# Startup loads, block-count matmuls and second-layer edge phase: own semaphore for the constants, unrolled counting loop, VectorE work split into a front and a back part

A Trainium2 kernel in raw Bass, reviewed for correctness before it was run.

## The reference

~~~python
import numpy as np
import jax
import jax.numpy as jnp
def _softmax(x, axis=-1):
    return jax.nn.softmax(x, axis=axis)
def _gelu(x):
    return jax.nn.gelu(x, approximate=True)
def _silu(x):
    return jax.nn.silu(x)
def _sigmoid(x):
    return jax.nn.sigmoid(x)
def _layernorm(x, axis=-1, eps=1e-05):
    m = jnp.mean(x, axis=axis, keepdims=True)
    v = jnp.var(x, axis=axis, keepdims=True)
    return (x - m) / jnp.sqrt(v + eps)
def _scatter_add(tgt, idx, src, axis=0):
    return tgt.at[idx].add(src)
def _segment_sum(src, seg, n):
    return jax.ops.segment_sum(src, seg, n)
kernel_name = 'mk_gnn_preln_d2_gnn_r32_6b7f76'
def setup_inputs(seed: int=0):
    np.random.seed(seed)
    _w = jnp.asarray
    def _rec_inputs():
        import jax
        import jax.numpy as jnp
        _gk = jax.random.key(seed)
        x = -0.000202 + 1 * jax.random.normal(jax.random.fold_in(_gk, 1), (50000, 128), jnp.float32)
        src = jax.random.randint(jax.random.fold_in(_gk, 2), (50000,), 0, 50000, jnp.int32)
        dst = jax.random.randint(jax.random.fold_in(_gk, 3), (50000,), 0, 50000, jnp.int32)
        _o = jnp.argsort(dst, stable=True)
        src = src[_o]
        dst = dst[_o]
        edge_weight = jax.random.uniform(jax.random.fold_in(_gk, 13), (50000,), jnp.float32, 0.0, 5)
        return (x, src, dst, edge_weight)
    x, src, dst, edge_weight = _rec_inputs()
    def _L0_gnn_setup():
        import jax, jax.numpy as jnp
        import numpy as np
        N_NODES = 50000
        N_EDGES = 50000
        CHANNELS = 128
        EXPANSION = 50
        CUTOFF = 5.0
        LOG2 = 0.6931471805599453
        def shifted_softplus(x):
            return jax.nn.softplus(x) - LOG2
        def gaussian_smearing(r, cutoff=CUTOFF, n=EXPANSION):
            centers = jnp.linspace(0.0, cutoff, n, dtype=r.dtype)
            delta = centers[1] - centers[0]
            coef = 1.0 / (2.0 * delta * delta)
            d = r[:, None] - centers[None, :]
            return jnp.exp(-coef * d * d)
        key = jax.random.key(seed)
        ks = jax.random.split(key, 12)
        C, F = (CHANNELS, EXPANSION)
        def lin(k, fan_in, shape):
            bound = 1.0 / np.sqrt(fan_in)
            return jax.random.uniform(k, shape, jnp.float32, -bound, bound)
        return {'features': jax.random.normal(ks[0], (N_NODES, C), jnp.float32), 'edge_distances': jax.random.uniform(ks[1], (N_EDGES,), jnp.float32) * CUTOFF, 'W_lin': lin(ks[2], C, (C, C)), 'Wf1': lin(ks[3], F, (F, C)), 'bf1': lin(ks[4], F, (C,)), 'Wf2': lin(ks[5], C, (C, C)), 'bf2': lin(ks[6], C, (C,)), 'Wm1': lin(ks[7], C, (C, C)), 'bm1': lin(ks[8], C, (C,)), 'Wm2': lin(ks[9], C, (C, C)), 'bm2': lin(ks[10], C, (C,)), 'senders': jax.random.randint(ks[11], (N_EDGES,), 0, N_NODES, jnp.int32), 'receivers': jax.random.randint(jax.random.fold_in(key, 99), (N_EDGES,), 0, N_NODES, jnp.int32)}
    _L0_gnn_all = _L0_gnn_setup()
    _L0_gnn_in = {k: v for k, v in _L0_gnn_all.items() if k in ('W_lin', 'Wf1', 'bf1', 'Wf2', 'bf2', 'Wm1', 'bm1', 'Wm2', 'bm2')}
    del _L0_gnn_all
    def _L1_gnn_setup():
        import jax, jax.numpy as jnp
        import numpy as np
        N = 10000
        E = 20000
        D_IN = 128
        D_OUT = 128
        key = jax.random.key(seed)
        k1, k2, k3, k4, k5, k6 = jax.random.split(key, 6)
        x = jax.random.normal(k1, (N, D_IN), dtype=jnp.float32)
        edge_index = jax.random.randint(k2, (2, E), 0, N, dtype=jnp.int64)
        s = 1.0 / np.sqrt(D_IN)
        W_self = jax.random.uniform(k3, (D_OUT, D_IN), jnp.float32, -s, s)
        b_self = jax.random.uniform(k4, (D_OUT,), jnp.float32, -s, s)
        W_neigh = jax.random.uniform(k5, (D_OUT, D_IN), jnp.float32, -s, s)
        b_neigh = jax.random.uniform(k6, (D_OUT,), jnp.float32, -s, s)
        return {'x': x, 'edge_index': edge_index, 'W_self': W_self, 'b_self': b_self, 'W_neigh': W_neigh, 'b_neigh': b_neigh}
    _L1_gnn_all = _L1_gnn_setup()
    _L1_gnn_in = {k: v for k, v in _L1_gnn_all.items() if k in ('W_self', 'b_self', 'W_neigh', 'b_neigh')}
    del _L1_gnn_all
    return {'x': x, 'src': src, 'dst': dst, 'edge_weight': edge_weight, 'L0_gnn_W_lin': _L0_gnn_in['W_lin'], 'L0_gnn_Wf1': _L0_gnn_in['Wf1'], 'L0_gnn_bf1': _L0_gnn_in['bf1'], 'L0_gnn_Wf2': _L0_gnn_in['Wf2'], 'L0_gnn_bf2': _L0_gnn_in['bf2'], 'L0_gnn_Wm1': _L0_gnn_in['Wm1'], 'L0_gnn_bm1': _L0_gnn_in['bm1'], 'L0_gnn_Wm2': _L0_gnn_in['Wm2'], 'L0_gnn_bm2': _L0_gnn_in['bm2'], 'L1_gnn_W_self': _L1_gnn_in['W_self'], 'L1_gnn_b_self': _L1_gnn_in['b_self'], 'L1_gnn_W_neigh': _L1_gnn_in['W_neigh'], 'L1_gnn_b_neigh': _L1_gnn_in['b_neigh']}
def reference(x, src, dst, edge_weight, L0_gnn_W_lin, L0_gnn_Wf1, L0_gnn_bf1, L0_gnn_Wf2, L0_gnn_bf2, L0_gnn_Wm1, L0_gnn_bm1, L0_gnn_Wm2, L0_gnn_bm2, L1_gnn_W_self, L1_gnn_b_self, L1_gnn_W_neigh, L1_gnn_b_neigh):
    import jax
    import jax.numpy as jnp
    def _L0_gnn_ref(features, edge_distances, W_lin, Wf1, bf1, Wf2, bf2, Wm1, bm1, Wm2, bm2, senders, receivers):
        import jax, jax.numpy as jnp
        import numpy as np
        N_NODES = 50000
        N_EDGES = 50000
        CHANNELS = 128
        EXPANSION = 50
        CUTOFF = 5.0
        LOG2 = 0.6931471805599453
        def shifted_softplus(x):
            return jax.nn.softplus(x) - LOG2
        def gaussian_smearing(r, cutoff=CUTOFF, n=EXPANSION):
            centers = jnp.linspace(0.0, cutoff, n, dtype=r.dtype)
            delta = centers[1] - centers[0]
            coef = 1.0 / (2.0 * delta * delta)
            d = r[:, None] - centers[None, :]
            return jnp.exp(-coef * d * d)
        h = features @ W_lin.T
        basis = gaussian_smearing(edge_distances)
        ef = shifted_softplus(basis @ Wf1 + bf1) @ Wf2 + bf2
        messages = h[senders] * ef
        agg = jax.ops.segment_sum(messages, receivers, num_segments=N_NODES)
        return shifted_softplus(agg @ Wm1 + bm1) @ Wm2 + bm2
    def _L1_gnn_ref(x, edge_index, W_self, b_self, W_neigh, b_neigh):
        import jax, jax.numpy as jnp
        import numpy as np
        N = 10000
        E = 20000
        D_IN = 128
        D_OUT = 128
        row, col = (edge_index[0], edge_index[1])
        n = x.shape[0]
        out = x @ W_self.T + b_self
        neigh = x[col] @ W_neigh.T + b_neigh
        agg = jax.ops.segment_sum(neigh, row, num_segments=n)
        count = jax.ops.segment_sum(jnp.ones((row.shape[0],), dtype=x.dtype), row, num_segments=n)
        count = jnp.clip(count, 1.0, None)[:, None]
        return out + agg / count
    edge_index = jnp.stack([src, dst])
    h = jnp.maximum(_layernorm(x, axis=-1), 0.0)
    x = x + _L0_gnn_ref(h, edge_weight, L0_gnn_W_lin, L0_gnn_Wf1, L0_gnn_bf1, L0_gnn_Wf2, L0_gnn_bf2, L0_gnn_Wm1, L0_gnn_bm1, L0_gnn_Wm2, L0_gnn_bm2, src, dst)
    h = jnp.maximum(_layernorm(x, axis=-1), 0.0)
    x = x + _L1_gnn_ref(h, edge_index, L1_gnn_W_self, L1_gnn_b_self, L1_gnn_W_neigh, L1_gnn_b_neigh)
    return x
_drawn_inputs = setup_inputs
def setup_inputs(seed=0):
    import zlib
    import numpy as np
    out = dict(_drawn_inputs(seed))
    spreads = {}
    factors = {'edge_weight': 8.0,
     'L0_gnn_W_lin': 8.0,
     'L0_gnn_Wf1': 8.0,
     'L0_gnn_bf1': 8.0,
     'L0_gnn_Wf2': 8.0,
     'L0_gnn_bf2': 8.0,
     'L0_gnn_Wm1': 8.0,
     'L0_gnn_bm1': 26.36,
     'L0_gnn_Wm2': 3.598,
     'L0_gnn_bm2': 29.482,
     'L1_gnn_W_self': 5.229,
     'L1_gnn_b_self': 41.759,
     'L1_gnn_W_neigh': 6.449,
     'L1_gnn_b_neigh': 45.873}
    for name, (base, spread) in spreads.items():
        noise = np.random.default_rng([zlib.crc32(name.encode()), seed]).standard_normal(out[name].shape)
        drawn = base * np.exp(spread * noise) if base else spread * noise
        out[name] = jnp.asarray(drawn.astype(out[name].dtype))
    for name, factor in factors.items():
        out[name] = (out[name] * factor).astype(out[name].dtype)
    return out
~~~

## The kernel before

This version passed the check below.

Parts that the change does not touch are left out, as marked.

~~~python
from contextlib import ExitStack
import numpy as np
import concourse.bass as bass
from concourse import mybir
N_ROWS = 50000
C = 128
P = 128
QT = 4
QROWS = QT * P
QUADS = -(-N_ROWS // QROWS)
ROWS = QUADS * QROWS
TABLE_ROWS = ROWS + P
CHAINS = 2
W2 = 132
BASIS = 50
BASIS_AT = (0, 64)
TILES = QUADS * QT
SPAN = 2 * P
MW = C + 1
AHEAD = 2
LAG = 12
HI, LO = -(-ROWS // 4096), 32
ZEROS = 4096
TOP = 40.0
LOG2 = 0.6931471805599453
LN_EPS = 1e-5
def over_quads(eng, step):
# ... lines 28 to 33 left out
    step(QUADS - 1, 1)
def wait_used(eng, used, q, back):
    if isinstance(q, int) and q < back:
        return
    eng.wait_ge(used, q - back + 1)
def hold(eng, passed):
    eng.sem_inc(passed, 1)
# ... lines 41 to 46 left out
def over_steps(eng, step):
# ... lines 48 to 56 left out
    for s in range(first + 4 * loops, QUADS + LAG):
        peeled(s)
def exists(q):
    return not isinstance(q, int) or q < QUADS
def gnn_kernel(nc, ins, out_dram):
    f32, i32, bf16 = mybir.dt.float32, mybir.dt.int32, mybir.dt.bfloat16
    ALU = mybir.AluOpType
    ACT = mybir.ActivationFunctionType
    AX = mybir.AxisListType
    with ExitStack() as ctx:
        def sb(name, shape, dt=f32):
            return ctx.enter_context(nc.sbuf_tensor(name, shape, dt))
        def sem(name):
            return ctx.enter_context(nc.semaphore(name))
        def dram(name, shape):
            return nc.dram_tensor(name, shape, f32, kind="Internal").ap()
# ... lines 73 to 143 left out
        bank = [ctx.enter_context(nc.psum_tensor(f"bank{k}", [P, 512], f32)) for k in range(8)]
        phase = [sem(f"phase{k}_done") for k in range(5)]
        msg_dram = dram("msg_table", [ROWS + SPAN, MW])
        off_dram = nc.dram_tensor("block_starts", [HI * LO], i32, kind="Internal").ap()
# ... lines 148 to 153 left out
        firsts = sb("firsts", [P, TILES])
        first_row = sb("first_row", [1, TILES], i32)
        start_row = sb("start_row", [1, HI * LO], i32)
        flag = sb("flag", [1, 1], i32)
        bias3 = sb("bias3", [P, 3, QROWS], bf16)
        ones3 = sb("ones3", [P, P], bf16)
        efs, clampu, ln_out, neu, nlu, distance = efb, absu, lu, posu, msg, junk[:].rearrange("p t c -> p (t c)")
        nxn = comb1[:, 0, :, :]
        iota4 = sb("iota4", [P, QROWS])
        weights += [(consts, "consts"), (qbase, "qbase"), (iota4, "iota4")]
        bf1_top, bf1_low, bm1_top, bm1_low = (cols[:, k:k + 1] for k in (5, 6, 7, 8))
        top, eps, minus_one = (cols[:, k:k + 1] for k in (9, 10, 11))
        srcs = sb("srcs", [P, 2, QT], i32)
        src_cols = sb("src_cols", [P, TILES], i32)
        dst_cols = sb("dst_cols", [P, TILES], i32)
        src_f = sb("src_f", [P, TILES])
        dst_f = sb("dst_f", [P, TILES])
        weights += [(src_cols, "src_cols"), (dst_cols, "dst_cols")]
        msgw = sb("msgw", [P, 2, QT, MW])
# ... lines 173 to 188 left out
        def s4(name):
            return ctx.enter_context(nc.semaphore("n2_" + name))
# ... lines 191 to 200 left out
        with ExitStack() as sems:
            def s0(name):
                return ctx.enter_context(nc.semaphore("s0_" + name))
            cur = sems.enter_context(nc.sbuf_tensor("cur", [P, TILES], i32))
            nxt = sems.enter_context(nc.sbuf_tensor("nxt", [P, TILES], i32))
            ends = sems.enter_context(nc.sbuf_tensor("ends", [P, 2, TILES], i32))
            curf = sems.enter_context(nc.sbuf_tensor("curf", [P, TILES], f32))
            nxtf = sems.enter_context(nc.sbuf_tensor("nxtf", [P, TILES], f32))
            lastf = sems.enter_context(nc.sbuf_tensor("lastf", [P, TILES], f32))
            bad = sems.enter_context(nc.sbuf_tensor("bad", [P, TILES], f32))
            hi_lo = sems.enter_context(nc.sbuf_tensor("hi_lo", [P, 2, TILES], i32))
            hi_lof = sems.enter_context(nc.sbuf_tensor("hi_lof", [P, 2, TILES], f32))
            hot_hi = sems.enter_context(nc.sbuf_tensor("hot_hi", [P, TILES, HI], bf16))
            hot_lo = sems.enter_context(nc.sbuf_tensor("hot_lo", [P, TILES, LO], bf16))
            by4 = sems.enter_context(nc.sbuf_tensor("by4", [P, 4 * HI], f32))
            count_cols = sems.enter_context(nc.sbuf_tensor("count_cols", [P, 4, HI], f32))
            per_hi = sems.enter_context(nc.sbuf_tensor("per_hi", [P, LO], f32))
            too_many = sems.enter_context(nc.sbuf_tensor("too_many", [HI, 2, LO], f32))
            starts = sems.enter_context(nc.sbuf_tensor("starts", [HI, LO], i32))
            violations = sems.enter_context(nc.sbuf_tensor("violations", [P, 4], f32))
            violated = sems.enter_context(nc.sbuf_tensor("violated", [P, 1], f32))
            part = sems.enter_context(nc.sbuf_tensor("part", [P, 9, C], f32))
            partb = sems.enter_context(nc.sbuf_tensor("partb", [P, 9, C], bf16))
            dst_loaded, hots_ready, counted4, by4_ready = s0("dst_loaded"), s0("hots_ready"), s0("counted4"), s0("by4_ready")
            sums_ready, per_hi_ready, starts_summed, starts_ready = s0("sums_ready"), s0("per_hi_ready"), s0("starts_summed"), s0("starts_ready")
            violated_ready, total_ready, flag_ready = s0("violated_ready"), s0("total_ready"), s0("flag_ready")
            starts_out, starts_in, pads_set, chain = s0("starts_out"), s0("starts_in"), s0("pads_set"), s0("chain")
            block = sems.enter_context(nc.Block())
            @block.sync
            def _(sp):
                for t, a in ((cur[:], ins["dst_flat"][0:ROWS].rearrange("(p t) -> p t", p=P)),
                             (nxt[:], ins["dst_flat"][1:ROWS + 1].rearrange("(p t) -> p t", p=P)),
                             (ends[:, 0, :], ins["tile_first"].partition_broadcast(P)),
                             (ends[:, 1, :], ins["tile_last"].partition_broadcast(P)),
                             (first_row[0:1, :], ins["tile_first"].unsqueeze(0))):
                    sp.dma_start(t, a).then_inc(dst_loaded, 16)
                for t, name in weights:
                    sp.dma_start(t[:], ins[name]).then_inc(weights_loaded, 16)
                for t, name in rows:
                    sp.dma_start(t[:], ins[name].partition_broadcast(P)).then_inc(weights_loaded, 16)
                sp.wait_ge(zeros_set, 1)
                sp.dma_start(msg_dram[ROWS:ROWS + SPAN, :].rearrange("(p w) c -> p (w c)", p=P), zeros[:, 0:2 * MW]).then_inc(pads_set, 16)
                sp.dma_start(h1_dram[ROWS:ROWS + SPAN, :].rearrange("(p w) c -> p (w c)", p=P), zeros[:, 0:2 * C]).then_inc(pads_set, 16)
                sp.wait_ge(starts_ready, 1)
                sp.dma_start(off_dram.rearrange("(h l) -> h l", h=HI), starts[:]).then_inc(starts_out, 16)
                sp.wait_ge(starts_out, 16)
                sp.dma_start(start_row[0:1, :], off_dram.unsqueeze(0)).then_inc(starts_in, 16)
                sp.wait_ge(starts_in, 16)
                sp.wait_ge(pads_set, 32)
                sp.wait_ge(weights_loaded, 16 * (len(weights) + len(rows)))
            @block.scalar
            def _(act):
                act.wait_ge(zeros_set, 1)
                for table in agg2:
                    for out, m in zero_parts(table, W2, TABLE_ROWS):
                        act.dma_start(out, zeros[:, 0:m]).then_inc(tables_zeroed, 16)
            @block.vector
            def _(dve):
                done = [0]
                def link(ins_):
                    done[0] += 1
                    ins_.then_inc(chain, 1)
                    dve.wait_ge(chain, done[0])
# ... lines 264 to 266 left out
                link(nc.vector.memset(violations[:], 0.0))
                dve.wait_ge(dst_loaded, 16 * 5)
                nc.vector.tensor_copy(curf[:], cur[:])
                nc.vector.tensor_copy(nxtf[:], nxt[:])
                nc.vector.tensor_copy(firsts[:], ends[:, 0, :])
                nc.vector.tensor_copy(lastf[:], ends[:, 1, :])
                nc.vector.tensor_scalar(hi_lo[:, 0, :], cur[:], 12, None, ALU.logical_shift_right)
                link(nc.vector.tensor_scalar(hi_lo[:, 1, :], cur[:], 7, LO - 1, ALU.logical_shift_right, ALU.bitwise_and))
                link(nc.vector.tensor_copy(hi_lof[:], hi_lo[:]))
                dve.wait_ge(weights_loaded, 16 * (len(weights) + len(rows)))
                nc.vector.tensor_tensor(hot_hi[:], iota[:, 0:HI].unsqueeze(1).broadcast_to([P, TILES, HI]),
                                        hi_lof[:, 0, :].unsqueeze(2).broadcast_to([P, TILES, HI]), ALU.is_equal)
                nc.vector.tensor_tensor(hot_lo[:], iota[:, 0:LO].unsqueeze(1).broadcast_to([P, TILES, LO]),
                                        hi_lof[:, 1, :].unsqueeze(2).broadcast_to([P, TILES, LO]), ALU.is_equal).then_inc(hots_ready, 1)
                link(nc.vector.tensor_tensor(bad[:], curf[:], nxtf[:], ALU.is_gt))
                link(nc.vector.tensor_reduce(out=violations[:, 0:1], in_=bad[:], axis=AX.X, op=ALU.add))
                link(nc.vector.tensor_tensor(bad[:], lastf[:], firsts[:], ALU.subtract))
                link(nc.vector.tensor_scalar(curf[:], bad[:], float(SPAN - 1), None, ALU.is_gt))
                link(nc.vector.tensor_reduce(out=violations[:, 1:2], in_=curf[:], axis=AX.X, op=ALU.add))
                nc.vector.tensor_copy(src_f[:], src_cols[:])
                nc.vector.tensor_copy(dst_f[:], dst_cols[:])
                for k, b in enumerate((bf2, bm2, bself)):
                    link(nc.vector.tensor_copy(partb[:, 3 * k, :], b[:]))
                    link(nc.vector.tensor_copy(part[:, 3 * k, :], partb[:, 3 * k, :]))
# ... lines 291 to 301 left out
                for k, b in enumerate((bf1, bm1)):
                    nc.vector.tensor_scalar(cols[:, 5 + 2 * k:6 + 2 * k], b, -1.0, TOP, ALU.mult, ALU.add)
                    link(nc.vector.tensor_scalar(cols[:, 6 + 2 * k:7 + 2 * k], b, -LOG2, None, ALU.add))
                dve.wait_ge(counted4, 1)
                link(nc.vector.tensor_copy(by4[:], bank[0][:, 0:4 * HI]))
                link(nc.vector.tensor_scalar(count_cols[:, 0, :], by4[:, 0:HI], quarter[:, 0:1], None, ALU.mult))
# ... lines 308 to 313 left out
                dve.wait_ge(sums_ready, 1)
                nc.vector.tensor_copy(per_hi[0:HI, :], bank[1][0:HI, 0:LO]).then_inc(per_hi_ready, 1)
                link(nc.vector.tensor_scalar(too_many[:, 0, :], bank[2][0:HI, 0:LO], float(SPAN), None, ALU.is_gt))
                link(nc.vector.tensor_reduce(out=violations[0:HI, 2:3], in_=too_many[:, 0, :], axis=AX.X, op=ALU.add))
                dve.wait_ge(starts_summed, 1)
                nc.vector.tensor_copy(starts[:], bank[3][0:HI, 0:LO]).then_inc(starts_ready, 1)
                link(nc.vector.tensor_tensor(too_many[:, 1, :], bank[3][0:HI, 0:LO], last_start[0:HI, :], ALU.is_gt))
                link(nc.vector.tensor_reduce(out=violations[0:HI, 3:4], in_=too_many[:, 1, :], axis=AX.X, op=ALU.add))
                nc.vector.tensor_reduce(out=violated[:], in_=violations[:], axis=AX.X, op=ALU.add).then_inc(violated_ready, 1)
                dve.wait_ge(total_ready, 1)
                nc.vector.tensor_copy(flag[0:1, 0:1], bank[4][0:1, 0:1]).then_inc(flag_ready, 1)
            @block.tensor
            def _(pe):
                pe.wait_ge(hots_ready, 1)
                nc.tensor.matmul(bank[0][:, 0:4 * HI], hot_lo[:, 0:4, :].rearrange("p t l -> p (t l)"),
                                 hot_hi[:, 0:4, :].rearrange("p t h -> p (t h)"), start=True, stop=False)
                with pe.Fori(1, QUADS - 1) as i:
                    nc.tensor.matmul(bank[0][:, 0:4 * HI], hot_lo[:, bass.ds(4 * i, 4), :].rearrange("p t l -> p (t l)"),
                                     hot_hi[:, bass.ds(4 * i, 4), :].rearrange("p t h -> p (t h)"), start=False, stop=False)
                nc.tensor.matmul(bank[0][:, 0:4 * HI], hot_lo[:, TILES - 4:TILES, :].rearrange("p t l -> p (t l)"),
                                 hot_hi[:, TILES - 4:TILES, :].rearrange("p t h -> p (t h)"), start=False, stop=True).then_inc(counted4, 1)
                pe.wait_ge(by4_ready, 1)
                counts_by_block = count_cols[:, 3, :]
                nc.tensor.matmul(bank[1][0:HI, 0:LO], counts_by_block, ones[:, 0:LO], start=True, stop=True)
                nc.tensor.matmul(bank[2][0:HI, 0:LO], counts_by_block, eye32, start=True, stop=True).then_inc(sums_ready, 1)
                nc.tensor.matmul(bank[3][0:HI, 0:LO], counts_by_block, upper32, start=True, stop=False)
                pe.wait_ge(per_hi_ready, 1)
                nc.tensor.matmul(bank[3][0:HI, 0:LO], upper_hi[:, 0:HI], per_hi[:], start=False, stop=True).then_inc(starts_summed, 1)
                pe.wait_ge(violated_ready, 1)
                nc.tensor.matmul(bank[4][0:1, 0:1], violated[:], ones[:, 0:1], start=True, stop=True).then_inc(total_ready, 1)
        ZEROED = 16 * sum(1 for table in agg2 for _ in zero_parts(table, W2, TABLE_ROWS))
        unfit = nc.values_load(flag[0:1, 0:1], min_val=0, max_val=1 << 30, skip_runtime_bounds_check_because="a count of violations")
        with nc.If(unfit == 0):
            with ExitStack() as sems:
                def sa(name):
                    return sems.enter_context(nc.semaphore("a_" + name))
# ... lines 350 to 370 left out
                def _(sp):
                    def load_ew(j):
# ... lines 373 to 375 left out
                        for half in range(2):
                            sp.dma_start(ew[64 * half:64 * half + 64, 0, :], ins["ew_rows"][2 * j + half, :].partition_broadcast(64)).then_inc(ew_loaded, 16)
                    def load_x(j, par):
                        if not at_first(j, 2):
                            sp.wait_ge(n_x1, j - 1)
                            hold(sp, sp_passed)
                        sp.dma_start(nx[:, par, :, :], tiles_of(ins["x"], j, C)).then_inc(x_loaded[par], 16)
                    def store_h1(j, par):
                        sp.wait_ge(n_h1, j + 1)
# ... lines 385 to 394 left out
                    def load_windows(j, par):
# ... lines 396 to 405 left out
                        for k, start in enumerate(starts_of):
                            sp.dma_start(win[:, par, k, :, :], msg_dram[bass.ds(start, SPAN), :].rearrange("(w p) c -> p w c", p=P)).then_inc(win_loaded[par], 16)
                    def step(s, even, odd, pair, slot):
                        if there(s - 7):
# ... lines 410 to 425 left out
                def _(pool):
                    def gather(q, par, t):
# ... lines 428 to 431 left out
                        nc.gpsimd.indirect_dma_start(
                            out=xg[:, par, t, :], out_offset=None, in_=ins["x"],
                            in_offset=bass.IndirectOffsetOnAxis(ap=srcs[:, par, t:t + 1], axis=0)).then_inc(gathered[par], 16)
                    def node_norm(j, par):
                        pool.wait_ge(n_rstd, j + 1)
# ... lines 437 to 457 left out
                def _(dve):
                    def take_src(q, par):
                        nc.vector.tensor_copy(srcs[:, par, :], src_cols[:, bass.ds(QT * q, QT)]).then_inc(src_ready, 1)
                    def row_stats(source, stats_, done):
                        for t in range(QT):
# ... lines 463 to 492 left out
                    def dst_column(q, par):
                        if not at_first(q, 2):
                            dve.wait_ge(msg_stored[par], half_count(q, par, 16) - 16)
                        nc.vector.tensor_copy(msgw[:, par, :, C], dst_f[:, bass.ds(QT * q, QT)]).then_inc(e_dst, 1)
                    def message(q, par):
                        dve.wait_ge(e_proj, q + 1)
# ... lines 499 to 501 left out
                    def window_dst(j, par):
                        dve.wait_ge(win_loaded[par], half_count(j, par, 64))
                        nc.vector.tensor_scalar(rel[:], win[:, par, :, :, C], qbase[:, bass.ds(j, 1)], None, ALU.subtract).then_inc(n_rel, 1)
                    def one_hots(j):
                        dve.wait_ge(n_rel, j + 1)
                        wait_used(dve, n_agg, j, 1)
                        nc.vector.tensor_tensor(hot[:], iota4[:].rearrange("p (t c) -> p t c", t=QT).unsqueeze(2).broadcast_to([P, QT, 2, P]),
                                                rel[:].unsqueeze(3).broadcast_to([P, QT, 2, P]), ALU.is_equal).then_inc(n_hot, 1)
                    def take_sums(j):
                        dve.wait_ge(n_agg, j + 1)
# ... lines 512 to 646 left out
                def _(pe):
# ... lines 648 to 660 left out
                    def filter_up(q, par, pair, slot):
                        pe.wait_ge(basis_ready, pair + 1)
                        wait_used(pe, e_soft, q, 1)
                        at = BASIS_AT[par]
                        nc.tensor.matmul(u_ps[:], wf1[at:at + BASIS, :], basis[at:at + BASIS, slot, :], start=True, stop=True).then_inc(e_u, 1)
                    def block_sums(j, par):
                        pe.wait_ge(n_hot, j + 1)
# ... lines 668 to 674 left out
                    def step(s, even, odd, pair, slot):
# ... lines 676 to 691 left out
                        if there(s - 7):
                            pe.wait_ge(n_aggT, s - 7 + 1)
                            wait_used(pe, n_soft, s - 7, 1)
                            nc.tensor.matmul(nu_ps[:], wm1[:], aggs[:], start=True, stop=True).then_inc(n_u, 1)
                        if there(s - 1):
                            pe.wait_ge(e_norm, s - 1 + 1)
# ... lines 698 to 704 left out
            with ExitStack() as sems:
                def sbm(name):
                    return sems.enter_context(nc.semaphore("b_" + name))
# ... lines 708 to 714 left out
                sameb = sems.enter_context(nc.sbuf_tensor("sameb", [P, QT, P], bf16))
                hotb = sems.enter_context(nc.sbuf_tensor("hotb", [P, QT, 2, P], bf16))
                pick = sems.enter_context(nc.sbuf_tensor("pick", [P, 2, QT, P], f32))
# ... lines 718 to 720 left out
                def _(sp):
                    def load(q, par):
                        if not at_first(q, 2):
                            sp.wait_ge(same_ready, q - 1)
                            hold(sp, sp_passed)
                        sp.dma_start(key_rows[:, par, :], ins["src_rows"][q, :].partition_broadcast(P)).then_inc(keys_loaded[par], 16)
                        if not at_first(q, 2):
                            sp.wait_ge(sumT_ready, q - 1)
                            hold(sp, sp_passed)
                        for t in range(QT):
                            first = sp.value_load(first_row[0:1, bass.ds(4 * q + t, 1)], min_val=0, max_val=ROWS - 1)
                            sp.dma_start(hwin[:, par, t, :, :], h1_dram[bass.ds(first, SPAN), :].rearrange("(w p) c -> p w c", p=P)).then_inc(win_loaded[par], 16)
                    over_quads(sp, load)
                @block.gpsimd
                def _(pool):
                    pool.wait_ge(tables_zeroed, ZEROED)
                    def step(q, par):
                        pool.wait_ge(comb_ready, q + 1)
                        pool.wait_ge(target_ready, q + 1)
                        pool.wait_ge(counted, q + 1)
                        for t in range(QT):
                            k = t % CHAINS
                            n = 32 * q + 16 * (t // CHAINS)
                            if not (isinstance(n, int) and n == 0):
                                pool.wait_ge(added[k], n)
                            hold(pool, pool_passed)
                            nc.gpsimd.indirect_dma_start(
                                out=agg2[k], out_offset=bass.IndirectOffsetOnAxis(ap=target[:, par, t:t + 1], axis=0),
                                in_=comb[:, par, t, :], in_offset=None, compute_op=ALU.add).then_inc(added[k], 16)
                    over_quads(pool, step)
                    for k in range(CHAINS):
                        pool.wait_ge(added[k], 32 * QUADS)
                @block.vector
                def _(dve):
                    for par in range(2):
                        nc.vector.memset(comb[:, par, :, C:W2], 0.0)
                    def step(q, par):
                        nc.vector.tensor_copy(idxf[:, par, :], src_f[:, bass.ds(QT * q, QT)]).then_inc(keyf, 1)
                        nc.vector.tensor_tensor(rel[:, :, 0], dst_f[:, bass.ds(QT * q, QT)], firsts[:, bass.ds(4 * q, QT)], ALU.subtract).then_inc(rel0, 1)
                        dve.wait_ge(rel0, q + 1)
                        nc.vector.tensor_scalar(rel[:, :, 1], rel[:, :, 0], -float(P), None, ALU.add).then_inc(rel1, 1)
                        dve.wait_ge(keyf, q + 1)
                        dve.wait_ge(keys_loaded[par], half_count(q, par, 16))
                        wait_used(dve, pick_ready, q, 1)
                        for t in range(QT):
                            last = nc.vector.tensor_scalar(sameb[:, t, :], key_rows[:, par, t * P:(t + 1) * P], idxf[:, par, t:t + 1], None, ALU.is_equal)
                        last.then_inc(same_ready, 1)
                        dve.wait_ge(rel1, q + 1)
                        for t in range(QT):
                            for w in range(2):
                                last = nc.vector.tensor_scalar(hotb[:, t, w, :], iota, rel[:, t, w:w + 1], None, ALU.is_equal)
                        last.then_inc(hot_ready, 1)
                        dve.wait_ge(same_ready, q + 1)
                        for t in range(QT):
                            last = nc.vector.tensor_tensor_reduce(out=junk[:, t, :], in0=sameb[:, t, :], in1=lower[:], scale=1.0,
                                                                  scalar=0.0, op0=ALU.mult, op1=ALU.add, accum_out=before[:, par, t:t + 1])
                        last.then_inc(before_ready, 1)
                        if not at_first(q, 2):
                            for k in range(CHAINS):
                                dve.wait_ge(added[k], 32 * (q - 1))
                        nc.vector.tensor_reduce(out=comb[:, par, :, C], in_=sameb[:], axis=AX.X, op=ALU.add).then_inc(counted, 1)
                        dve.wait_ge(before_ready, q + 1)
                        nc.vector.tensor_scalar(spare[:, par, :], before[:, par, :], 1.0, dump, ALU.min, ALU.mult).then_inc(spare_ready, 1)
                        dve.wait_ge(spare_ready, q + 1)
                        nc.vector.tensor_tensor(target[:, par, :], spare[:, par, :], idxf[:, par, :], ALU.max).then_inc(target_ready, 1)
                    over_quads(dve, step)
                @block.tensor
                def _(pe):
                    def front(q):
                        pe.wait_ge(hot_ready, q + 1)
                        wait_used(pe, picksb, q, 1)
                        for w in range(2):
                            for t in range(QT):
                                last = nc.tensor.matmul(pick_ps[w][:, t * P:(t + 1) * P], hotb[:, t, w, :], sameb[:, t, :], start=True, stop=True)
                        last.then_inc(pick_ready, 1)
# ... lines 796 to 813 left out
                def _(act):
# ... lines 815 to 821 left out
                    def step(q, par):
# ... lines 823 to 828 left out
                        if not at_first(q, 2):
                            for k in range(CHAINS):
                                act.wait_ge(added[k], 32 * (q - 1))
                        nc.scalar.activation(comb[:, par, :, 0:C], neigh_ps[:].rearrange("p (t c) -> p t c", t=QT), ACT.Copy).then_inc(comb_ready, 1)
                    over_quads(act, step)
        with nc.Else():
# ... lines 835 to 845 left out
            with ExitStack() as sems:
                def s1(name):
                    return sems.enter_context(nc.semaphore("e1_" + name))
# ... lines 849 to 866 left out
                def _(sp):
                    def load(q, par):
# ... lines 869 to 872 left out
                        hold(sp, sp_passed)
                        sp.dma_start(idx[:, par, :, :].rearrange("p a t -> p (a t)"), ins["edge_cols"][q, :, :]).then_inc(idx_loaded[par], 16)
                        wait_used(sp, same_ready, q, 2)
                        hold(sp, sp_passed)
                        sp.dma_start(key_rows[:, par, :], ins["dst_rows"][q, :].partition_broadcast(P)).then_inc(keys_loaded[par], 16)
                    def pair(j, n):
                        if not isinstance(j, int) or j >= 2:
                            sp.wait_ge(squared, j - 1)
                        hold(sp, sp_passed)
                        for half in range(2):
                            sp.dma_start(ew[64 * half:64 * half + 64, n, :],
                                         ins["ew_rows"][2 * j + half, :].partition_broadcast(64)).then_inc(ew_loaded, 16)
                    pair(0, 0)
                    load(0, 0)
                    load(1, 1)
                    with sp.Fori(0, QUADS // 2 - 1) as i:
                        sp.wait_ge(squared, i + 1)
                        hold(sp, sp_passed)
                        for half in range(2):
                            sp.dma_start(ew[64 * half:64 * half + 64, 0, :],
                                         ins["ew_rows"][2 * i + (2 + half), :].partition_broadcast(64)).then_inc(ew_loaded, 16)
                        for par in range(2):
                            q = 2 * i + (2 + par)
# ... lines 896 to 898 left out
                            hold(sp, sp_passed)
                            sp.dma_start(idx[:, par, :, :].rearrange("p a t -> p (a t)"), ins["edge_cols"][q, :, :]).then_inc(idx_loaded[par], 16)
                            sp.wait_ge(same_ready, 2 * i + (par + 1))
                            hold(sp, sp_passed)
                            sp.dma_start(key_rows[:, par, :], ins["dst_rows"][q, :].partition_broadcast(P)).then_inc(keys_loaded[par], 16)
                @block.gpsimd
                def _(pool):
                    def gather(q, par, t):
# ... lines 907 to 910 left out
                        nc.gpsimd.indirect_dma_start(
                            out=xg[:, par, t, :], out_offset=None, in_=ins["x"],
                            in_offset=bass.IndirectOffsetOnAxis(ap=idx[:, par, 0, t:t + 1], axis=0)).then_inc(gathered[par], 16)
                    def add(q, par, t):
                        if t == 0:
                            pool.wait_ge(comb_ready, q + 1)
                            pool.wait_ge(target_ready, q + 1)
                        k = t % CHAINS
                        n = 32 * q + 16 * (t // CHAINS)
# ... lines 920 to 938 left out
                def _(dve):
# ... lines 940 to 967 left out
                    def keys(q, par):
# ... lines 969 to 978 left out
                        for t in range(QT):
                            last = nc.vector.tensor_tensor_reduce(out=junk[:, t, :], in0=same[:, par, t, :], in1=lower[:], scale=1.0,
                                                                  scalar=0.0, op0=ALU.mult, op1=ALU.add, accum_out=before[:, par, t:t + 1])
                        last.then_inc(before_ready, 1)
                        dve.wait_ge(before_ready, q + 1)
                        nc.vector.tensor_scalar(spare[:, par, :], before[:, par, :], 1.0, dump, ALU.min, ALU.mult).then_inc(spare_ready, 1)
                        dve.wait_ge(spare_ready, q + 1)
                        if not (isinstance(q, int) and q < 2):
                            for k in range(CHAINS):
                                dve.wait_ge(added[k], 32 * (q - 1))
                        nc.vector.tensor_tensor(target[:, par, :], spare[:, par, :], idxf[:, par, :], ALU.max).then_inc(target_ready, 1)
                    def filter_in(q, par):
                        dve.wait_ge(u_ready, q + 1)
# ... lines 992 to 998 left out
                    def message(q, par):
                        dve.wait_ge(ef_ready, q + 1)
                        wait_used(dve, msg_ready, q, 1)
                        nc.vector.tensor_tensor(efb[:].rearrange("p (t c) -> p t c", t=QT), ef_ps[:].rearrange("p (t c) -> p t c", t=QT),
                                                bf2[:].unsqueeze(1).broadcast_to([P, QT, C]), ALU.add).then_inc(efb_ready, 1)
                        dve.wait_ge(efb_ready, q + 1)
                        dve.wait_ge(hs_ready, q + 1)
# ... lines 1006 to 1084 left out
                def _(pe):
                    def filter_up(q, par):
# ... lines 1087 to 1090 left out
                        nc.tensor.matmul(u_ps[:], wf1[at:at + BASIS, :], basis[at:at + BASIS, 0, :],
                                         start=True, stop=True).then_inc(u_ready, 1)
                    def filter_down(q):
                        pe.wait_ge(su_ready, q + 1)
# ... lines 1095 to 1138 left out
            with ExitStack() as sems:
                def s2(name):
                    return sems.enter_context(nc.semaphore("n1_" + name))
# ... lines 1142 to 1154 left out
                def _(sp):
                    def load(q, par):
# ... lines 1157 to 1160 left out
                        for k in range(CHAINS):
                            sp.dma_start(agg_in(k, par), quad_rows(agg1[k], q, C)).then_inc(loaded[par], 16)
                        sp.dma_start(flat(nx, par), quad_rows(ins["x"], q, C)).then_inc(loaded[par], 16)
                    over_quads(sp, load)
                @block.gpsimd
                def _(pool):
# ... lines 1167 to 1174 left out
                    def step(q, par):
# ... lines 1176 to 1179 left out
                        nc.gpsimd.tensor_tensor(efb[:].rearrange("p (t c) -> p t c", t=QT), x1[:, par, :, :],
                                                bself[:].unsqueeze(1).broadcast_to([P, QT, C]), ALU.add).then_inc(x1b_ready, 1)
                        pool.wait_ge(xn_ready, q + 1)
                        if not (isinstance(q, int) and q < 2):
# ... lines 1184 to 1289 left out
                def _(pe):
                    def agg_up(q):
# ... lines 1292 to 1298 left out
                        wait_used(pe, absu_ready, q, 1)
                        nc.tensor.matmul(u_ps[:], wm1[:], aT[:], start=True, stop=True).then_inc(u_ready, 1)
                    def mlp_down(q):
                        pe.wait_ge(su_ready, q + 1)
# ... lines 1303 to 1324 left out
            with ExitStack() as sems:
                def s3(name):
                    return sems.enter_context(nc.semaphore("e2_" + name))
# ... lines 1328 to 1337 left out
                def _(sp):
                    def load(q, par):
# ... lines 1340 to 1343 left out
                        hold(sp, sp_passed)
                        sp.dma_start(idx[:, par, :, :].rearrange("p a t -> p (a t)"), ins["edge_cols"][q, :, :]).then_inc(idx_loaded[par], 16)
                        wait_used(sp, same_ready, q, 2)
                        hold(sp, sp_passed)
                        sp.dma_start(key_rows[:, par, :], ins["src_rows"][q, :].partition_broadcast(P)).then_inc(keys_loaded[par], 16)
                    over_quads(sp, load)
                @block.gpsimd
                def _(pool):
                    def gather(q, par, t):
# ... lines 1353 to 1356 left out
                        nc.gpsimd.indirect_dma_start(
                            out=xg[:, par, t, :], out_offset=None, in_=h1_dram,
                            in_offset=bass.IndirectOffsetOnAxis(ap=idx[:, par, 1, t:t + 1], axis=0)).then_inc(gathered[par], 16)
                    def add(q, par, t):
                        if t == 0:
                            pool.wait_ge(comb_ready, q + 1)
                            pool.wait_ge(target_ready, q + 1)
                            pool.wait_ge(counted, q + 1)
                        k = t % CHAINS
# ... lines 1366 to 1491 left out
CENTERS = (np.arange(BASIS, dtype=np.float32) / np.float32(BASIS - 1)) * np.float32(5.0)
def kernel(x, src, dst, edge_weight, L0_gnn_W_lin, L0_gnn_Wf1, L0_gnn_bf1, L0_gnn_Wf2, L0_gnn_bf2, L0_gnn_Wm1, L0_gnn_bm1,
# ... lines 1494 to 1550 left out
    for name, a in arrays.items():
        a = np.ascontiguousarray(a)
        given[f"in_{name}"] = a
        ins[name] = nc.dram_tensor(f"in_{name}", a.shape, mybir.dt.from_np(a.dtype), kind="ExternalInput").ap()
    out = nc.dram_tensor("out", (ROWS, C), mybir.dt.float32, kind="ExternalOutput").ap()
# ... lines 1556 to 1559 left out
~~~

## The change

The constants get their own semaphore, so the one-hot build and the block counts can start before all the weights have arrived. ScalarE holds its table-zeroing DMAs back until the weights have landed. The counting matmuls are unrolled in Python instead of running in a dynamic loop. In the second edge phase VectorE runs the comparisons, ranks and counts of quad q+1 before it waits for the scatter-adds that free the buffers of quad q, and one broadcast `tensor_tensor` replaces eight one-hot instructions.

~~~diff
--- before.py
+++ after.py
@@ -159,9 +159,9 @@
         ones3 = sb("ones3", [P, P], bf16)
         efs, clampu, ln_out, neu, nlu, distance = efb, absu, lu, posu, msg, junk[:].rearrange("p t c -> p (t c)")
         nxn = comb1[:, 0, :, :]
         iota4 = sb("iota4", [P, QROWS])
-        weights += [(consts, "consts"), (qbase, "qbase"), (iota4, "iota4")]
+        weights += [(qbase, "qbase"), (iota4, "iota4")]
         bf1_top, bf1_low, bm1_top, bm1_low = (cols[:, k:k + 1] for k in (5, 6, 7, 8))
         top, eps, minus_one = (cols[:, k:k + 1] for k in (9, 10, 11))
         srcs = sb("srcs", [P, 2, QT], i32)
         src_cols = sb("src_cols", [P, TILES], i32)
@@ -223,8 +223,9 @@
             partb = sems.enter_context(nc.sbuf_tensor("partb", [P, 9, C], bf16))
             dst_loaded, hots_ready, counted4, by4_ready = s0("dst_loaded"), s0("hots_ready"), s0("counted4"), s0("by4_ready")
             sums_ready, per_hi_ready, starts_summed, starts_ready = s0("sums_ready"), s0("per_hi_ready"), s0("starts_summed"), s0("starts_ready")
             violated_ready, total_ready, flag_ready = s0("violated_ready"), s0("total_ready"), s0("flag_ready")
+            consts_loaded = s0("consts_loaded")
             starts_out, starts_in, pads_set, chain = s0("starts_out"), s0("starts_in"), s0("pads_set"), s0("chain")
             block = sems.enter_context(nc.Block())
             @block.sync
             def _(sp):
@@ -233,8 +234,9 @@
                              (ends[:, 0, :], ins["tile_first"].partition_broadcast(P)),
                              (ends[:, 1, :], ins["tile_last"].partition_broadcast(P)),
                              (first_row[0:1, :], ins["tile_first"].unsqueeze(0))):
                     sp.dma_start(t, a).then_inc(dst_loaded, 16)
+                sp.dma_start(consts[:], ins["consts"]).then_inc(consts_loaded, 16)
                 for t, name in weights:
                     sp.dma_start(t[:], ins[name]).then_inc(weights_loaded, 16)
                 for t, name in rows:
                     sp.dma_start(t[:], ins[name].partition_broadcast(P)).then_inc(weights_loaded, 16)
@@ -250,8 +252,9 @@
                 sp.wait_ge(weights_loaded, 16 * (len(weights) + len(rows)))
             @block.scalar
             def _(act):
                 act.wait_ge(zeros_set, 1)
+                act.wait_ge(weights_loaded, 16 * (len(weights) + len(rows)))
                 for table in agg2:
                     for out, m in zero_parts(table, W2, TABLE_ROWS):
                         act.dma_start(out, zeros[:, 0:m]).then_inc(tables_zeroed, 16)
             @block.vector
@@ -272,13 +275,14 @@
                 nc.vector.tensor_copy(lastf[:], ends[:, 1, :])
                 nc.vector.tensor_scalar(hi_lo[:, 0, :], cur[:], 12, None, ALU.logical_shift_right)
                 link(nc.vector.tensor_scalar(hi_lo[:, 1, :], cur[:], 7, LO - 1, ALU.logical_shift_right, ALU.bitwise_and))
                 link(nc.vector.tensor_copy(hi_lof[:], hi_lo[:]))
-                dve.wait_ge(weights_loaded, 16 * (len(weights) + len(rows)))
+                dve.wait_ge(consts_loaded, 16)
                 nc.vector.tensor_tensor(hot_hi[:], iota[:, 0:HI].unsqueeze(1).broadcast_to([P, TILES, HI]),
                                         hi_lof[:, 0, :].unsqueeze(2).broadcast_to([P, TILES, HI]), ALU.is_equal)
                 nc.vector.tensor_tensor(hot_lo[:], iota[:, 0:LO].unsqueeze(1).broadcast_to([P, TILES, LO]),
                                         hi_lof[:, 1, :].unsqueeze(2).broadcast_to([P, TILES, LO]), ALU.is_equal).then_inc(hots_ready, 1)
+                dve.wait_ge(weights_loaded, 16 * (len(weights) + len(rows)))
                 link(nc.vector.tensor_tensor(bad[:], curf[:], nxtf[:], ALU.is_gt))
                 link(nc.vector.tensor_reduce(out=violations[:, 0:1], in_=bad[:], axis=AX.X, op=ALU.add))
                 link(nc.vector.tensor_tensor(bad[:], lastf[:], firsts[:], ALU.subtract))
                 link(nc.vector.tensor_scalar(curf[:], bad[:], float(SPAN - 1), None, ALU.is_gt))
@@ -324,15 +328,12 @@
                 nc.vector.tensor_copy(flag[0:1, 0:1], bank[4][0:1, 0:1]).then_inc(flag_ready, 1)
             @block.tensor
             def _(pe):
                 pe.wait_ge(hots_ready, 1)
-                nc.tensor.matmul(bank[0][:, 0:4 * HI], hot_lo[:, 0:4, :].rearrange("p t l -> p (t l)"),
-                                 hot_hi[:, 0:4, :].rearrange("p t h -> p (t h)"), start=True, stop=False)
-                with pe.Fori(1, QUADS - 1) as i:
-                    nc.tensor.matmul(bank[0][:, 0:4 * HI], hot_lo[:, bass.ds(4 * i, 4), :].rearrange("p t l -> p (t l)"),
-                                     hot_hi[:, bass.ds(4 * i, 4), :].rearrange("p t h -> p (t h)"), start=False, stop=False)
-                nc.tensor.matmul(bank[0][:, 0:4 * HI], hot_lo[:, TILES - 4:TILES, :].rearrange("p t l -> p (t l)"),
-                                 hot_hi[:, TILES - 4:TILES, :].rearrange("p t h -> p (t h)"), start=False, stop=True).then_inc(counted4, 1)
+                for q in range(QUADS):
+                    last = nc.tensor.matmul(bank[0][:, 0:4 * HI], hot_lo[:, QT * q:QT * q + QT, :].rearrange("p t l -> p (t l)"),
+                                            hot_hi[:, QT * q:QT * q + QT, :].rearrange("p t h -> p (t h)"), start=(q == 0), stop=(q == QUADS - 1))
+                last.then_inc(counted4, 1)
                 pe.wait_ge(by4_ready, 1)
                 counts_by_block = count_cols[:, 3, :]
                 nc.tensor.matmul(bank[1][0:HI, 0:LO], counts_by_block, ones[:, 0:LO], start=True, stop=True)
                 nc.tensor.matmul(bank[2][0:HI, 0:LO], counts_by_block, eye32, start=True, stop=True).then_inc(sums_ready, 1)
@@ -736,9 +737,8 @@
                     pool.wait_ge(tables_zeroed, ZEROED)
                     def step(q, par):
                         pool.wait_ge(comb_ready, q + 1)
                         pool.wait_ge(target_ready, q + 1)
-                        pool.wait_ge(counted, q + 1)
                         for t in range(QT):
                             k = t % CHAINS
                             n = 32 * q + 16 * (t // CHAINS)
                             if not (isinstance(n, int) and n == 0):
@@ -753,11 +753,12 @@
                 @block.vector
                 def _(dve):
                     for par in range(2):
                         nc.vector.memset(comb[:, par, :, C:W2], 0.0)
-                    def step(q, par):
+                    def front(q, par):
+                        wait_used(dve, target_ready, q, 2)
                         nc.vector.tensor_copy(idxf[:, par, :], src_f[:, bass.ds(QT * q, QT)]).then_inc(keyf, 1)
-                        nc.vector.tensor_tensor(rel[:, :, 0], dst_f[:, bass.ds(QT * q, QT)], firsts[:, bass.ds(4 * q, QT)], ALU.subtract).then_inc(rel0, 1)
+                        nc.vector.tensor_tensor(rel[:, :, 0], dst_f[:, bass.ds(QT * q, QT)], firsts[:, bass.ds(QT * q, QT)], ALU.subtract).then_inc(rel0, 1)
                         dve.wait_ge(rel0, q + 1)
                         nc.vector.tensor_scalar(rel[:, :, 1], rel[:, :, 0], -float(P), None, ALU.add).then_inc(rel1, 1)
                         dve.wait_ge(keyf, q + 1)
                         dve.wait_ge(keys_loaded[par], half_count(q, par, 16))
@@ -765,25 +766,30 @@
                         for t in range(QT):
                             last = nc.vector.tensor_scalar(sameb[:, t, :], key_rows[:, par, t * P:(t + 1) * P], idxf[:, par, t:t + 1], None, ALU.is_equal)
                         last.then_inc(same_ready, 1)
                         dve.wait_ge(rel1, q + 1)
-                        for t in range(QT):
-                            for w in range(2):
-                                last = nc.vector.tensor_scalar(hotb[:, t, w, :], iota, rel[:, t, w:w + 1], None, ALU.is_equal)
-                        last.then_inc(hot_ready, 1)
+                        nc.vector.tensor_tensor(hotb[:], iota.unsqueeze(1).unsqueeze(1).broadcast_to([P, QT, 2, P]),
+                                                rel[:].unsqueeze(3).broadcast_to([P, QT, 2, P]), ALU.is_equal).then_inc(hot_ready, 1)
                         dve.wait_ge(same_ready, q + 1)
                         for t in range(QT):
                             last = nc.vector.tensor_tensor_reduce(out=junk[:, t, :], in0=sameb[:, t, :], in1=lower[:], scale=1.0,
                                                                   scalar=0.0, op0=ALU.mult, op1=ALU.add, accum_out=before[:, par, t:t + 1])
                         last.then_inc(before_ready, 1)
+                        nc.vector.tensor_reduce(out=counts[:, par, :], in_=sameb[:], axis=AX.X, op=ALU.add).then_inc(counted, 1)
+                        dve.wait_ge(before_ready, q + 1)
+                        nc.vector.tensor_scalar(spare[:, par, :], before[:, par, :], 1.0, dump, ALU.min, ALU.mult).then_inc(spare_ready, 1)
+                    def back(q, par):
+                        dve.wait_ge(spare_ready, q + 1)
                         if not at_first(q, 2):
                             for k in range(CHAINS):
                                 dve.wait_ge(added[k], 32 * (q - 1))
-                        nc.vector.tensor_reduce(out=comb[:, par, :, C], in_=sameb[:], axis=AX.X, op=ALU.add).then_inc(counted, 1)
-                        dve.wait_ge(before_ready, q + 1)
-                        nc.vector.tensor_scalar(spare[:, par, :], before[:, par, :], 1.0, dump, ALU.min, ALU.mult).then_inc(spare_ready, 1)
-                        dve.wait_ge(spare_ready, q + 1)
+                        nc.vector.tensor_copy(comb[:, par, :, C], counts[:, par, :])
                         nc.vector.tensor_tensor(target[:, par, :], spare[:, par, :], idxf[:, par, :], ALU.max).then_inc(target_ready, 1)
+                    front(0, 0)
+                    def step(q, par):
+                        if exists(q + 1):
+                            front(q + 1, 1 - par)
+                        back(q, par)
                     over_quads(dve, step)
                 @block.tensor
                 def _(pe):
                     def front(q):
~~~

## The check

The check is the build for the chip, then a run in the instruction-level simulator with its race detector on. The run must end, and the outputs must be finite and agree with the reference within bounds. The ways it can end:

A. it passes
B. a data race: two accesses to the same memory (SBUF, PSUM or DRAM) that nothing orders, a PSUM bank conflict among them
C. a semaphore race: a wait that different increments can meet, or an increment or clear that is not ordered with a wait and can change what the wait sees
D. deadlock or hang: instructions wait on each other for ever, whether the build finds the cycle, the simulator stops, or the run times out
E. NaN or inf turns up in an output or on the way
F. wrong values: finite, but they differ from the reference by more than the check allows
G. a read of memory that was never written or still holds another tile's data, or an access out of bounds
H. the build refuses the kernel: no space, an operand or instruction that the hardware rules do not allow, or a check of the builder such as low-precision accumulation
I. the chip stops the program with an error

## The review, before the run

Sizes: QUADS = 98, TILES = 392, HI = 13, QT = 4, CHAINS = 2.

**Order inside the edge phase (highest risk).** VectorE now issues front(0), front(1), back(0), front(2), back(1), and so on. front(q+1) has three outside waits.
- `wait_used(dve, target_ready, q, 2)` becomes target_ready >= q. back(q-1), already issued, supplies it.
- `wait_used(dve, pick_ready, q, 1)` becomes pick_ready >= q+1, the picks of quad q. They need front(q) and older ScalarE copies.
- `keys_loaded` for q+1 comes from SP, behind `sp.wait_ge(sumT_ready, q - 1)` of load(q), which is quad q-2. ScalarE may first have to finish comb(q-4), whose `added` wait covers quads through q-6.

back(q) waits for `added[k]` >= 32*(q-1), the adds through quad q-2. Those need back(q-2) and comb(q-2). Nothing in front(q+1) needs back(q), so no cycle is visible.

**Trip counts.** front runs once for quad 0 and once from each of steps 0..96. `exists(98)` is false, so there are 98 fronts and 98 backs. The last step is peeled with an integer (`step(QUADS - 1, 1)`), so a symbolic q+1 stays inside the tables.

**Buffers by parity.** idxf, spare, before and counts at `par` are rewritten by front(q+2). It waits for target_ready >= q+1, which is raised after front(q) and back(q) have read them. Fronts 0 and 1 skip the wait and touch different halves.

**Single buffers.**
- sameb and hotb are rewritten only after pick_ready shows that TensorE has read them.
- VectorE's own read of sameb for counts precedes the `rel0` wait of the next front.
- rel is rewritten after the previous front has passed `before_ready`, which follows the one-hot instruction that read rel.

**Read after write on VectorE.** The Trainium skill's VectorE page says program order alone does not make this safe. `back` waits for `spare_ready` >= q+1. The spare instruction follows the counts reduce in the same in-order queue, so `tensor_copy(comb..., counts...)` is covered. Startup already relies on this where one semaphore covers hot_hi and hot_lo.

**comb and target against the scatter.** Pool no longer waits for `counted`. The count column is now copied just before the instruction that raises `target_ready`, which Pool still awaits. Both writes in back follow the `added` waits, so the DMAs of quad q-2 have finished with that half. ScalarE writes columns 0:C, which are disjoint, behind its own `added` wait.

**One-hot shape.** iota becomes [P,1,1,P] and broadcasts to [P,4,2,128]. rel is [P,4,2] and broadcasts along the last axis. The first half already issues a `tensor_tensor` of this shape with `rel[:].unsqueeze(3)`. The values are still exact 0 and 1.

**Constants.** All three weights_loaded waits shown use `16 * (len(weights) + len(rows))`, so the smaller list stays consistent. VectorE waits for consts_loaded before reading iota. TensorE's reads of ones and eye32 follow `by4_ready`, which comes after both waits. src_cols and the bias columns are read after the moved weights wait. Later blocks follow the block's end.

**Startup deadlock.** ScalarE's added wait is met by DMAs that SP issues before SP's own `zeros_set` wait. The edge phase still waits for `tables_zeroed`.

**Counting matmuls.** q = 0..97 covers tiles 0..391 once. Only q = 0 has start set, and the last matmul raises counted4. The output is 52 columns in one bank with one open group, which fits the accumulation rule on the Trainium skill's PSUM page.

**Least trust.** `counts` is used as [P,2,QT], but no hunk declares it, so it must already exist in omitted code with that shape and an fp32 dtype. A wrong shape or a missing name would stop the build. That iota is a view of consts is also not shown, but it is used bare, like eye32 and upper32, as an access pattern. Neither point shows an actual fault.

Chances: A 83%, B 5%, C 1%, D 3%, E 1%, F 1%, G 1%, H 4%, I 1%.

Forecast: A

## The result

The version passed the check.

## Which parts matter

Each of these was run through the same check:

- the change without its part at lines 328 to 740 (from `nc.tensor.matmul(bank[0][:, 0:4 * HI], hot_lo[:, 0:4, :].rearrange("p `) of the kernel before: passed the check

## Why

The change passed as a whole. It also passed without its part at lines 328 to 740, which holds the unrolled counting matmuls and the removal of Pool's `counted` wait. Neither of those is needed for the pass. No run isolates any other part, so the rest below follows from the printed lines.

**Order of front and back.** The queue on VectorE is front(0), front(1), back(0), front(2), back(1), and so on. front(q+1) meets `wait_used(dve, target_ready, q, 2)` as target_ready >= q. back(q-1) raises the count to q and stands earlier in the same queue. With 1 in place of 2, front(1) would wait for target_ready >= 1. That is raised only by back(0), which stands behind front(1), so VectorE would wait on itself (not run). The `exists(q + 1)` test gives 98 fronts and 98 backs for QUADS = 98.

**Values carried from front to back.** front(q+1) runs before back(q), so whatever back(q) reads must survive one later front. `idxf`, `spare` and `counts` are all indexed by `par`, and front(q+1) writes the other half. With a single slot, quad 0's targets and counts would be built from quad 1 or would race with its writes (not run). `sameb` and `hotb` have one slot. front(q+1) rewrites them only after pick_ready >= q+1, when TensorE has read quad q's.

**Scatter buffers.** Each quad adds 32 to each `added[k]`: two adds of 16. back(q) waits for 32*(q-1), so the adds of quads 0 to q-2 are complete before `comb[:, par, :, C]` and `target` of that parity are written again. Besides the zeroed tables and the earlier adds, those adds need back(q-2) and ScalarE's part of quad q-2; no printed line makes either wait for back(q).

**Pool without `counted`.** `counted` now belongs to the reduce into `counts`, so it no longer says anything about `comb`. The write into `comb` is the `tensor_copy` that stands directly before the instruction raising `target_ready`, for which Pool still waits. This holds in both runs: with Pool's `counted` wait restored, the only tie between that copy and the scatter is still `target_ready`. Raising `target_ready` before the copy would leave the count column unordered with the DMA (not run).

**Constants.** `consts` leaves `weights` and has its own semaphore, so every printed wait on `16 * (len(weights) + len(rows))` still matches its increments. VectorE waits for `consts_loaded` before it reads `iota`. TensorE's reads of `ones` and `eye32` come after `by4_ready`, hence after both VectorE waits. Leaving `consts` in the list as well would load it a second time, unordered with the read of `iota` (not run). ScalarE's new wait is met by DMAs that SP issues before its own `zeros_set` wait.

**Counting matmuls.** The 98 slices cover tiles 0 to 391 once, with `start` only at q = 0. They form one group of 52 columns in `bank[0]`. Both the loop and the unrolled form pass.

The evidence does not settle whether the new target_ready wait in front is necessary beside queue order. It also does not settle how much time the new order saves. Lines left out, among them the declaration of `counts` and TensorE's back part, are vouched for only by the pass.

## On a chip

The copy into `comb` carries no semaphore of its own; the scatter DMA sees it only through the completion of the next VectorE instruction. The Trainium skill's VectorE page says the drain between two operations is not a data-visibility fence, and measures cases in which one intervening operation or a semaphore cures a stale same-engine read. It gives no measurement for a DMA reading behind a later instruction's increment, so a chip run would have to confirm that reliance.

## The review in hindsight

The forecast of A was right. The deciding step was writing out the queue as "front(0), front(1), back(0), front(2), back(1)" and turning each wait into a number. In particular, target_ready >= q is supplied by back(q-1), "already issued". That showed that the new wait in front cannot block the queue, and the parity paragraph closed the overwriting of what back still has to read.

The review also saw that dropping Pool's `counted` wait is safe because the copy into `comb` precedes the instruction that raises `target_ready`. It could have gone one step further: after the change `counted` no longer marks a write to `comb` at all, so keeping the wait would not have protected the column.

The place named as least trusted, `counts`, caused no failure. Its declaration is in lines left out, and the review rightly treated it as a small risk rather than a fault.

## What to carry to other kernels

When a step is split so that the front of trip q+1 runs before the back of trip q, write out the new queue order. Check that each wait in the front can be met, through other engines too, without anything that stands later in it, and that every value passed from front to back has a slot that survives one more front.

When a semaphore's increment moves to an instruction with a different output, ask again what each wait on it still protects. Here `target_ready` carries the ordering, and the check passed with Pool's `counted` wait and without it.
